# A change to a kernel

A Trainium2 kernel in raw Bass. Each change is traced through the code before it is run; then its result is given, and at the end why.

## The inputs

From the reference program:

~~~python
kernel_name = 'mk_early_fusion_d1_tok_img1024_r4_7d7561'
~~~

The reference program's inputs, by name, type and shape:

~~~text
x: float32 [32, 3, 224, 224]
txt: float32 [32, 128, 256]
L0_tok_W_embed: float32 [768, 256]
L0_tok_b_embed: float32 [256]
L0_tok_pos_embed: float32 [1, 196, 256]
L0_attn_Wq: float32 [8, 32, 32]
L0_attn_Wk: float32 [8, 32, 32]
L0_attn_Wv: float32 [8, 32, 32]
L0_attn_W1: float32 [256, 256]
L0_attn_W2: float32 [256, 256]
L0_attn_gn_w: float32 [256]
L0_attn_gn_b: float32 [256]
L0_ffn_gate_w: float32 [8, 256]
L0_ffn_w1: float32 [8, 256, 1024]
L0_ffn_w2: float32 [8, 1024, 256]
~~~

## The kernel

This version passes the check below. Parts that the changes do not touch are left out, as marked.

~~~python
from contextlib import ExitStack
import concourse.bass as bass
from concourse import mybir
F32 = mybir.dt.float32
F16 = mybir.dt.float16
U32 = mybir.dt.uint32
I32 = mybir.dt.int32
ALU = mybir.AluOpType
ACT = mybir.ActivationFunctionType
AX = mybir.AxisListType
RADD_MAX = bass.bass_isa.ReduceOp.max
P = 128
B = 32
SIDE, PATCH = 14, 16
CIN = 3
WPIX = SIDE * PATCH
NPATCH = SIDE * SIDE
NTXT = 128
S = NPATCH + NTXT
D = 256
DH = D // P
HEADS, HD = 8, 32
HPH = P // HD
HP = NPATCH // 2
CH = ((0, HP), (HP, HP), (NPATCH, NTXT))
NE, FF = 8, 1024
FO = FF // P
CAP = 2 * S // NE
G = 4
NG = B // G
SL = G * CAP
SC = ((0, 128), (128, 128), (256, SL - 256))
ROWS = NE * G
ROUNDS = (CAP + 7) // 8
NSENT = ROUNDS * 8 - CAP
RW = S + NSENT
EPS = 1e-5
JH = PATCH // 2
CI = CIN * PATCH
ES = CIN * PATCH * PATCH // P
EX = 2 * CI
LEFT = ES
XS = 2048.0
WP = DH * FF + FO * D
WH = DH * FF
DVE_PAIRS = (2,)
ACT_PAIRS = FO // 2 - len(DVE_PAIRS)
NPH = 12
C_DQ = 0
C_DK = C_DQ + DH * S
C_KD = C_DK + DH * S
C_MASK = C_KD + 2 * HEADS
C_BD = C_MASK + P
C_ID = C_BD + P
C_ROW = C_ID + P
C_ALL = C_ROW + 1
GAP = (0, 12, 2, 2, 4, 4, 4, 4, 16, 3, 14, 3)
GAP_LAST = 13
GAP_ROUTE = 3
GAP_ROUND = 4
PREP_AT = ((0, "reduce"), (1, "scales"), (2, "hi"), (4, "lo"), (5, "reduce"), (7, "scales"), (7, "hi"), (9, "lo"))
COST = {"gather": 0.648, "mm1": 6 * 0.324, "mm2": 12 * 0.256}
def expert_steps():
    def begin(e):
        return ([("mm1", e, 0), ("mm1", e, 1)] if e < NE else []) + \
            ([("gather", e + 1, hf) for hf in range(DH)] if e + 1 < NE else [])
    steps = [("gather", 0, hf) for hf in range(DH)] + begin(0)
    for e in range(NE):
        steps += [("mm1", e, f) for f in range(2, FO)] + begin(e + 1)
        steps += [("mm2", e, c, half) for c in range(3) for half in range(2)]
    return steps
def plan(attend, experts, prepare):
    front = []
    if attend:
        front = [(GAP[0], ("attn", 0, 0))]
        for s in range(G):
            for p in range(1, NPH):
                front.append((GAP_LAST if (s, p) == (G - 1, 10) else GAP[p], ("attn", s, p)))
                if p == 9 and s + 1 < G:
                    front.append((0, ("attn", s + 1, 0)))
# ... lines 81 to 101 left out
def build(nc, x, txt, We, be, pos, Wq, Wk, Wv, W1, W2, gnw, gnb, gate, w1, w2, const, out):
    ctx = ExitStack()
    with ctx:
        def sb(name, shape, dt=F32):
            return ctx.enter_context(nc.sbuf_tensor(name, shape, dt))
        sems = []
        def sem(name):
            h = ctx.enter_context(nc.semaphore(name))
            sems.append(h)
            return h
        wscr = nc.dram_tensor("w_split", (NE, 2, P, WP), F16, kind="Internal").ap()
        scr_x = [nc.dram_tensor(f"x_split{k}", (G * S, 2 * D), F16, kind="Internal").ap() for k in range(2)]
        scr_slot = nc.dram_tensor("choice_slot", (ROWS * CAP, 2), F32, kind="Internal").ap()
# ... lines 115 to 148 left out
        qT = sb("qT", [P, DH, S])
# ... lines 150 to 156 left out
        sq = sb("sq", [P, 3, D])
        ss = sb("ss", [P, 3 * HEADS])
        ssb = sb("ssb", [P, 3 * HEADS])
        rg = sb("rg", [P, 3 * HEADS])
        rn = xh
# ... lines 162 to 202 left out
        pa = ctx.enter_context(nc.psum_tensor("pa", [P, 4, 512], F32))
        pf = ctx.enter_context(nc.psum_tensor("pf", [P, 4, 512], F32))
# ... lines 205 to 215 left out
        (M_EMB, M_XT, M_QK, M_VK, M_GS, M_SA, M_SB, M_RET, M_RT, M_W2, M_X2T, M_RTR) = mm
# ... lines 217 to 219 left out
        c_scA, c_scB, c_sq, c_ss, c_ssb, c_rg, c_rn, c_oT, c_h2 = (
            sem("c_" + n) for n in ("scA", "scB", "sq", "ss", "ssb", "rg", "rn", "oT", "h2"))
# ... lines 222 to 231 left out
        def barrier():
            nc.sync.sem_clear(range(sems[0].num, sems[-1].num + 1))
            nc.all_engine_barrier(sem_only=True)
        def patches(t, j, c):
            rows = SIDE // 2
            return t[:, rows * c:rows * (c + 1), :].rearrange("p a (b j) -> p a b j", j=PATCH)[:, :, :, j]
        def load_image(sp, i, s):
            def rows(c, shift):
                return x[i, c].rearrange("(a i) w -> i a w", i=PATCH)[:, :, shift:WPIX]
            for half in range(2):
                for c in range(CIN):
                    q = CI * half + PATCH * c
                    sp.dma_start(xt[q:q + PATCH, :, 0:WPIX - JH * half], rows(c, JH * half)).then_inc(d_x, 16)
                q = EX + PATCH * half
                sp.dma_start(xt[q:q + PATCH, :, :], rows(half, 0)).then_inc(d_x, 16)
                sp.dma_start(xe[q:q + PATCH, :, 0:WPIX - JH * half], rows(2, JH * half)).then_inc(d_x, 16)
            sp.dma_start(h[:, s % 2, 2, :], txt[i]).then_inc(d_h[s % 2], 16)
        n_x = 16 * 2 * (CIN + 2)
        def take_left(act):
            def col(t, j):
                return t[EX:P, :, :].rearrange("p a (b j) -> p a b j", j=PATCH)[:, :, :, j:j + 2]
            act.copy(col(xt, 0), col(xt, LEFT))
            act.copy(col(xt, 2), col(xt, JH + LEFT))
            act.copy(col(xt, 4), col(xe, LEFT)).then_inc(c_xe, 1)
        with nc.Block(no_gpsimd_drain=True) as block:
            @block.sync
            def _(sp):
                sp.dma_start(cst[:, :], const).then_inc(d_setup, 16)
                sp.dma_start(posb[0:HP, :, :], pos[0].rearrange("(c p) d -> p c d", c=2)).then_inc(d_setup, 16)
                sp.dma_start(bebc[:, :], be.partition_broadcast(P)).then_inc(d_setup, 16)
                sp.dma_start(w1g[:, :, :], W1.rearrange("(h p) d -> p h d", h=DH)).then_inc(d_setup, 16)
# ... lines 263 to 282 left out
            def _(act):
                act.wait_ge(s_init, 3)
                for r in range(HPH):
                    a = slice(HD * r, HD * (r + 1))
                    for dst, w in ((wqb[a, :, a], Wq), (wkvb[a, :, 1, a], Wk), (wvraw[a, :, a], Wv)):
                        act.dma_start(dst, w.rearrange("(h r) d e -> r d h e", h=DH)[r]).then_inc(d_setup, 16)
                act.wait_ge(d_x, n_x)
                take_left(act)
            @block.gpsimd
            def _(pool):
                pool.memset(slot[:, :, :, :], 0.0).then_inc(s_pool, 1)
                pool.wait_ge(s_pool, 1)
            @block.vector
            def _(dve):
# ... lines 297 to 311 left out
                dve.tensor_scalar(w2g[:, :, :], w2g[:, :, :], 0.5, None, ALU.mult)
                dve.tensor_reduce(vsum[:, :], wvraw[:, :, :], AX.X, ALU.add).then_inc(s_v, 1)
                dve.wait_ge(s_v, 1)
                dve.tensor_scalar(vsum[:, :], vsum[:, :], -1.0 / HD, None, ALU.mult).then_inc(s_v, 1)
                dve.wait_ge(s_v, 2)
                for hf in range(DH):
# ... lines 318 to 320 left out
        def body(g, parity, attend, experts, prepare=False, more=True, ahead=True):
            steps = plan(attend, experts, prepare)
            def img(s):
                return g * G + s
            with nc.Block(no_gpsimd_drain=True) as block:
                @block.sync
                def _(sp):
                    def load_raw(n):
                        e = (n + 1) % NE
                        sp.dma_start(raw[n % 2][:, 0, :].rearrange("p (h f) -> p h f", h=DH),
                                     w1[e].rearrange("(h p) f -> p h f", h=DH)).then_inc(d_raw[n % 2], 16)
                        sp.dma_start(raw[n % 2][:, 1, :].rearrange("p (o d) -> p o d", o=FO),
                                     w2[e].rearrange("(o p) d -> p o d", o=FO)).then_inc(d_raw[n % 2], 16)
# ... lines 334 to 336 left out
                    for step in steps:
# ... lines 338 to 343 left out
                        if step[0] == "attn" and step[2] == 10:
# ... lines 345 to 348 left out
                            sp.dma_start(rows[0:NPATCH].rearrange("(c p) d -> p c d", c=2),
                                         xhl[0:HP, s % 2, 0:2, :, :].rearrange("p c k d -> p c (k d)"))\
                                .then_inc(d_xh[s % 2], 16)
                            sp.dma_start(rows[NPATCH:S],
                                         xhl[:, s % 2, 2, :, :].rearrange("p k d -> p (k d)")).then_inc(d_xh[s % 2], 16)
                        if step[0] == "attn" and step[2] == 9:
                            s = step[1]
                            sp.wait_ge(c_h2, s + 1)
                            rows = out[img(s)]
                            sp.dma_start(rows[0:NPATCH].rearrange("(c p) d -> p c d", c=2), h2[0:HP, s % 2, 0:2, :])\
                                .then_inc(d_out[s % 2], 16)
                            sp.dma_start(rows[NPATCH:S], h2[:, s % 2, 2, :]).then_inc(d_out[s % 2], 16)
                        if step[0] == "topk":
# ... lines 362 to 368 left out
                            with nc.allow_non_contiguous_dma(reason="two words per slot"):
                                for c, (k0, n) in enumerate(SC):
                                    sp.dma_start(slot[0:n, :, c, :], per[:, k0:k0 + n, :].rearrange("e k t -> k e t"))\
                                        .then_inc(d_tail, 16)
# ... lines 373 to 390 left out
                    if attend and ahead:
                        sp.wait_ge(d_x, n_x * G)
                        sp.wait_ge(d_h[0], 16 * (G // 2))
                    if experts and more:
                        for k in range(2):
                            sp.wait_ge(d_w[k][0], 16 * (NE // 2))
                @block.tensor
                def _(pe):
                    def embed(s):
                        if s:
                            pe.wait_ge(d_x, n_x * s)
                            pe.wait_ge(c_xe, s)
                            pe.wait_ge(c_oT, s)
                        for c in range(2):
                            for j in range(ES):
                                last = pe.matmul(pa[0:HP, 2, D * c:D * (c + 1)], patches(xt, j, c), we[:, j, :],
                                                 start=j == 0, stop=j == ES - 1)
                        last.then_inc(M_EMB, 1)
                    def turn(src, bank, pad):
                        for hf in range(DH):
                            for c, (t0, n) in enumerate(CH):
                                n, t0 = (P, P * c) if pad else (n, t0)
                                last = pe.transpose(pa[:, bank + hf, t0:t0 + n], src[0:n, c, P * hf:P * (hf + 1)],
                                                    ident[0:n, 0:n])
                        return last
                    def project_qk(s):
                        pe.wait_ge(c_xT, s + 1)
                        if s:
                            pe.wait_ge(c_lg, s)
                        for k in range(2):
                            for hf in range(DH):
                                lhs = wqb[:, hf, :] if k == 0 else wkvb[:, hf, 1, :]
                                last = pe.matmul(pa[:, 2 * k + hf, 0:S], lhs, xT[:, hf, :], start=True, stop=True)
                        last.then_inc(M_QK, 1)
                    def project_vk(s):
                        pe.wait_ge(c_q, s + 1)
                        for c, (t0, n) in enumerate(CH):
                            if c == 2:
                                pe.wait_ge(c_k, s + 1)
                            w = 2 if c < 2 else 1
                            bank = pa[0:n, c, :].rearrange("p (w h e) -> p w h e", w=2, h=DH)
                            for hf in range(DH):
                                last = pe.matmul(bank[:, 0:w, hf, :], xT[:, hf, t0:t0 + n], wkvb[:, hf, 0:w, :],
                                                 start=hf == 0, stop=True, skip_group_check=True)
                        last.then_inc(M_VK, 1)
                    def gated_state(s):
# ... lines 437 to 442 left out
                        pe.wait_ge(c_kt, s + 1)
                        for hf in range(DH):
                            for upto in range(2):
                                o = P * (2 * hf + upto)
                                for c in range(upto + 1):
                                    last = pe.matmul(pa[:, 0, o:o + P], kt[0:HP, c, P * hf:P * (hf + 1)],
                                                     v[0:HP, c, P * hf:P * (hf + 1)], start=c == 0, stop=c == upto)
                        last.then_inc(M_GS, 1)
                    def scores(c, place):
                        t0, n = CH[c]
                        for head in range(HEADS):
                            hf, r = head // HPH, head % HPH
                            a = slice(HD * r, HD * (r + 1))
                            o = 256 * place + P * hf
                            last = pe.matmul(pa[0:n, r, o:o + n], kT[a, hf, t0:t0 + n], qT[a, hf, t0:t0 + n],
                                             start=True, stop=True)
                        return last
                    def retain(s):
                        pe.wait_ge(c_scB, s + 1)
                        for c, (t0, n) in enumerate(CH):
                            o, bank = (D * c, 0) if c < 2 else (0, 1)
                            if c:
                                for hf in range(DH):
                                    pe.matmul(pa[0:n, bank, o + P * hf:o + P * (hf + 1)], qT[:, hf, t0:t0 + n],
                                              sbd[:, hf, c - 1, :], start=hf == 0, stop=False, skip_group_check=True)
                            for head in range(HEADS):
                                a = slice(HD * head, HD * (head + 1))
                                last = pe.matmul(pa[0:n, bank, o + HD * head:o + HD * (head + 1)],
                                                 sc[0:n, c, head, 0:n], v[0:n, c, a],
                                                 start=c == 0 and head == 0, stop=True, skip_group_check=True)
                        last.then_inc(M_RET, 1)
                    def mix(s):
                        pe.wait_ge(c_oT, s + 1)
                        for c, (t0, n) in enumerate(CH):
                            o, bank = (D * c, 0) if c < 2 else (0, 1)
                            for hf in range(DH):
                                last = pe.matmul(pa[0:n, bank, o:o + D], oT[:, hf, t0:t0 + n], w2g[:, hf, :],
                                                 start=hf == 0, stop=hf == DH - 1)
                        last.then_inc(M_W2, 1)
                    def attention(s, p):
                        if p == 0:
                            embed(s)
                        elif p == 1:
                            pe.wait_ge(c_xh, s + 1)
                            turn(xh, 1, False).then_inc(M_XT, 1)
                        elif p == 2:
                            project_qk(s)
                        elif p == 3:
                            project_vk(s)
                        elif p == 4:
                            gated_state(s)
                        elif p == 5:
                            pe.wait_ge(c_s2, s + 1)
                            pe.wait_ge(c_state, s + 1)
                            scores(0, 0)
                            scores(1, 1).then_inc(M_SA, 1)
                        elif p == 6:
                            pe.wait_ge(c_scA, s + 1)
                            scores(2, 0).then_inc(M_SB, 1)
                        elif p == 7:
                            retain(s)
                        elif p == 8:
                            pe.wait_ge(c_rn, s + 1)
                            turn(rn, 2, False).then_inc(M_RT, 1)
                        elif p == 9:
                            mix(s)
                        elif p == 10:
                            pe.wait_ge(c_xs, s + 1)
                            turn(xs, 0, True).then_inc(M_X2T, 1)
                        elif p == 11:
                            pe.wait_ge(c_x2T, s + 1)
                            for c in range(3):
                                for hf in range(DH):
                                    last = pe.matmul(pa[:, 3, NE * c:NE * (c + 1)], x2T[:, hf, P * c:P * (c + 1)],
                                                     gateT[:, hf, :], start=hf == 0, stop=hf == DH - 1)
                            last.then_inc(M_RTR, 1)
                    def gather(e, hf):
                        if hf == 0:
                            pe.wait_ge(d_gath[e % 2], 48 * (e // 2 + 1))
                        if e:
                            pe.wait_ge(c_gelu, FO * (e - 1) + hf + 1)
                        for part in range(2):
                            for c, (k0, n) in enumerate(SC):
                                o = D * part + P * hf
                                last = pe.transpose(turned[:, hf, part, k0:k0 + n], xg[0:n, e % 2, c, o:o + P],
                                                    ident16[0:n, 0:n])
                        last.then_inc(m_g, 1)
# ... lines 530 to 547 left out
                    def second(e, c, half):
# ... lines 549 to 553 left out
                        if half == 0 and 3 * e + c >= 2:
                            pe.wait_ge(c_y, 3 * e + c - 1)
                        bank = 2 + (3 * e + c) % 2
                        k = 3 * FO // 2 * half
                        for f in range(FO // 2 * half, FO // 2 * (half + 1)):
                            for hp, wp in ((0, 0), (0, 1), (1, 0)):
                                o = D * f
                                last = pe.matmul(pf[0:n, bank, 0:D], h1[:, e % 2, hp, f, k0:k0 + n],
                                                 wr[:, e % 2, 1, wp, o:o + D], start=k == 0, stop=k == 3 * FO - 1)
                                k += 1
                        if half:
                            last.then_inc(m_2, 1)
                    for step in steps:
# ... lines 567 to 574 left out
                        elif step[0] == "route":
                            pe.wait_ge(c_prob, 1)
                            for c, (t0, n) in enumerate(CH):
                                last = pe.transpose(pa[0:ROWS, 1, t0:t0 + n],
                                                    prob[0:n, c, :, :].rearrange("p e s -> p (e s)"), ident[0:n, 0:n])
                            last.then_inc(m_pT, 1)
                @block.scalar
                def _(act):
                    def load_weights(e, k):
                        if e >= NE and not more:
                            return
                        e = e % NE
                        act.dma_start(wr[:, e % 2, k, :, :].rearrange("p a b -> p (a b)"), wscr[e, k])\
                            .then_inc(d_w[k][e % 2], 16)
                    def attention(s, p):
                        if p == 1:
                            act.wait_ge(M_XT, s + 1)
                            act.copy(xT[:, :, :], pa[:, 1:3, 0:S]).then_inc(c_xT, 1)
                        elif p == 3:
                            act.wait_ge(M_VK, s + 1)
                            act.copy(v[0:HP, 0:2, :], pa[0:HP, 0:2, 0:D])
                            act.copy(v[:, 2, :], pa[:, 2, 0:D]).then_inc(c_v, 1)
                        elif p == 4:
                            act.wait_ge(M_GS, s + 1)
                            act.activation(th[:, :, :], pa[:, 2:4, 0:S], ACT.Tanh, scale=0.5).then_inc(c_th, 1)
                        elif p == 5 and (ahead or s + 1 < G):
                            act.wait_ge(d_x, n_x * (s + 1))
                            take_left(act)
                        elif p == 7:
                            act.wait_ge(M_RET, s + 1)
                            act.square(sq[0:HP, 0:2, :], pa[0:HP, 0, :].rearrange("p (c d) -> p c d", c=2))
                            act.square(sq[:, 2, :], pa[:, 1, 0:D]).then_inc(c_sq, 1)
                        elif p == 10:
                            act.wait_ge(c_xs, s + 1)
                            if s >= 2:
                                act.wait_ge(d_xh[s % 2], 32 * (s // 2))
                            act.copy(xhl[:, s % 2, :, 0, :], xs[:, :, :]).then_inc(c_hi, 1)
                            act.wait_ge(M_X2T, s + 1)
                            act.copy(x2T[:, :, :], pa[:, 0:2, 0:3 * P]).then_inc(c_x2T, 1)
                    if experts:
                        load_weights(1, 0)
                        load_weights(1, 1)
                    for step in steps:
                        if step[0] == "attn":
                            attention(*step[1:])
                        elif step[0] == "mm1":
                            e, f = step[1:]
                            m = FO * e + f
                            act.wait_ge(m_1, m + 1)
                            if m >= 4:
# ... lines 625 to 627 left out
                            if f == FO - 1 and e + 2 <= NE:
                                load_weights(e + 2, 0)
                            if f % 2 and f // 2 not in DVE_PAIRS:
                                act.wait_ge(c_gelu, m + 1)
                                if f == 1 and e >= 2:
# ... lines 633 to 662 left out
                def _(dve):
                    def normalise(src, stats, means, n, done, scale, out_, c_stats, c_means, c_scale):
                        for c in range(3):
                            last = dve.bn_stats(stats[:, c, :], src[:, c, :])
                        last.then_inc(c_stats, 1)
                        dve.wait_ge(c_stats, n)
# ... lines 669 to 673 left out
                        for c in range(3):
                            last = dve.tensor_scalar(out_[:, c, :], src[:, c, :], means[:, c, 0:1], scale[:, c:c + 1],
                                                     ALU.subtract, ALU.mult)
                        last.then_inc(done, 1)
                    def score_mask(s, c, place):
                        n = CH[c][1]
                        src = pa[0:n, :, 256 * place:256 * (place + 1)].rearrange("p r (h n) -> p r h n", h=2)[:, :, :, 0:n]
                        dst = sc[0:n, c, :, 0:n].rearrange("p (h r) n -> p r h n", h=2)
                        m = mask[0:n, 0:n].unsqueeze(1).unsqueeze(1).broadcast_to([n, HPH, 2, n])
                        return dve.tensor_tensor(dst, src, m, ALU.mult)
                    def attention(s, p):
                        if p == 0:
                            dve.wait_ge(M_EMB, s + 1)
                            if s:
                                dve.wait_ge(d_h[s % 2], 16 * (s // 2 + s % 2))
                            dve.tensor_tensor(h[0:HP, s % 2, 0:2, :],
                                              pa[0:HP, 2, :].rearrange("p (c d) -> p c d", c=2), posb[0:HP, :, :],
                                              ALU.add).then_inc(c_h, 1)
                            dve.wait_ge(c_h, s + 1)
                            normalise(h[:, s % 2, :, :], st, mv, s + 1, c_xh, rs, xh, c_st, c_mv, c_rs)
                        elif p == 2:
                            dve.wait_ge(M_QK, s + 1)
                            dve.tensor_tensor(qT[:, :, :], pa[:, 0:2, 0:S], dq, ALU.mult).then_inc(c_q, 1)
                            dve.tensor_tensor(kT[:, :, :], pa[:, 2:4, 0:S], dk, ALU.mult).then_inc(c_k, 1)
                        elif p == 3:
                            dve.wait_ge(c_v, s + 1)
                            dve.tensor_tensor(
                                kt[0:HP, :, :].rearrange("p c (h e) -> p c h e", h=HEADS),
                                pa[0:HP, 0:2, D:2 * D].rearrange("p c (h e) -> p c h e", h=HEADS),
                                kd[0:HP, :, :].unsqueeze(3).broadcast_to([HP, 2, HEADS, HD]), ALU.mult)\
                                .then_inc(c_kt, 1)
                        elif p == 4:
                            dve.wait_ge(M_GS, s + 1)
                            dve.tensor_tensor(sbd[:, :, :, :].rearrange("p h u e -> p (h u) e"),
                                              pa[:, 0, :].rearrange("p (k e) -> p k e", k=4),
                                              bd.unsqueeze(1).broadcast_to([P, 4, P]), ALU.mult).then_inc(c_state, 1)
                            dve.wait_ge(c_th, s + 1)
                            dve.scalar_tensor_tensor(s2[:, :, :], th[:, :, :], 1.0, pa[:, 2:4, 0:S], ALU.add, ALU.mult)\
                                .then_inc(c_s2, 1)
                        elif p == 5:
                            dve.wait_ge(M_SA, s + 1)
                            score_mask(s, 0, 0)
                            score_mask(s, 1, 1).then_inc(c_scA, 1)
                        elif p == 6:
                            dve.wait_ge(M_SB, s + 1)
                            score_mask(s, 2, 0).then_inc(c_scB, 1)
                        elif p == 7:
                            dve.wait_ge(c_sq, s + 1)
                            dve.tensor_reduce(ss[:, :], sq[:, :, :].rearrange("p c (h e) -> p (c h) e", h=HEADS),
                                              AX.X, ALU.add).then_inc(c_ss, 1)
                            dve.wait_ge(c_rg, s + 1)
                            r = rg[:, :].rearrange("p (c h) -> p c h", c=3)
                            dve.tensor_tensor(
                                rn[0:HP, 0:2, :].rearrange("p c (h e) -> p (c h) e", h=HEADS),
                                pa[0:HP, 0, :].rearrange("p (k e) -> p k e", e=HD),
                                rg[0:HP, 0:2 * HEADS].unsqueeze(2).broadcast_to([HP, 2 * HEADS, HD]), ALU.mult)
                            dve.tensor_tensor(
                                rn[:, 2, :].rearrange("p (h e) -> p h e", h=HEADS),
                                pa[:, 1, 0:D].rearrange("p (h e) -> p h e", h=HEADS),
                                rg[:, 2 * HEADS:3 * HEADS].unsqueeze(2).broadcast_to([P, HEADS, HD]), ALU.mult)\
                                .then_inc(c_rn, 1)
                        elif p == 8:
                            dve.wait_ge(M_RT, s + 1)
                            dve.wait_ge(c_s2b, s + 1)
                            for hf in range(DH):
                                last = dve.scalar_tensor_tensor(oT[:, hf, :], pa[:, 2 + hf, 0:S], gn[:, 0, hf:hf + 1],
                                                                s2b[:, hf, :], ALU.mult, ALU.add)
                            last.then_inc(c_oT, 1)
                        elif p == 9:
                            dve.wait_ge(M_W2, s + 1)
                            if s >= 2:
                                dve.wait_ge(d_out[s % 2], 32 * (s // 2))
                            dve.tensor_tensor(h2[0:HP, s % 2, 0:2, :],
                                              pa[0:HP, 0, :].rearrange("p (c d) -> p c d", c=2),
                                              h[0:HP, s % 2, 0:2, :], ALU.add)
                            dve.tensor_tensor(h2[:, s % 2, 2, :], pa[:, 1, 0:D], h[:, s % 2, 2, :], ALU.add)\
                                .then_inc(c_h2, 1)
                            dve.wait_ge(c_h2, s + 1)
                            if s:
# ... lines 753 to 759 left out
                    def softmax():
                        dve.wait_ge(c_lg, G)
                        over = lg[:, :, :, :].rearrange("p c e s -> p c s e")
                        dve.tensor_reduce(lmax[:, :, :], over, AX.X, ALU.max).then_inc(c_soft, 1)
                        dve.wait_ge(c_soft, 1)
                        dve.tensor_tensor(ldif[:, :, :, :], lg[:, :, :, :],
                                          lmax[:, :, :].unsqueeze(2).broadcast_to([P, 3, NE, G]), ALU.subtract)\
                            .then_inc(c_soft, 1)
                        dve.wait_ge(c_exp, 1)
                        dve.tensor_reduce(lsum[:, :, :], lexp[:, :, :, :].rearrange("p c e s -> p c s e"), AX.X, ALU.add)\
                            .then_inc(c_soft, 1)
                        dve.wait_ge(c_soft, 3)
                        dve.reciprocal(lrec[:, :, :], lsum[:, :, :]).then_inc(c_soft, 1)
                        dve.wait_ge(c_soft, 4)
                        dve.tensor_tensor(prob[:, :, :, :], lexp[:, :, :, :],
                                          lrec[:, :, :].unsqueeze(2).broadcast_to([P, 3, NE, G]), ALU.mult)\
                            .then_inc(c_prob, 1)
                    def choose(r):
                        if r < 0:
                            dve.wait_ge(m_pT, 1)
                            dve.tensor_copy(val[:, 0, 0:S], pa[0:ROWS, 1, 0:S]).then_inc(c_val, 1)
                            dve.wait_ge(c_val, 1)
                        else:
                            k = slice(8 * r, 8 * r + 8)
                            src, dst = val[:, 0 if r == 0 else 1, :], val[:, 1, :]
                            dve.max(top[:, k], src).then_inc(c_top, 1)
                            dve.wait_ge(c_top, 3 * r + 1)
                            dve.max_index(topi[:, k], top[:, k], src).then_inc(c_top, 1)
                            dve.match_replace(dst, top[:, k], src, -1.0).then_inc(c_top, 1)
                            dve.wait_ge(c_top, 3 * r + 3)
                    def chosen():
                        dve.tensor_copy(pack[:, :, 1], top[:, NSENT:]).then_inc(c_pick, 1)
                        dve.tensor_scalar(pack[:, :, 0].bitcast(U32), topi[:, NSENT:], rowbase, None, ALU.add)\
                            .then_inc(c_pick, 1)
                    def gathered(e, hf):
                        dve.wait_ge(m_g, DH * e + hf + 1)
                        dve.tensor_copy(xin[:, e % 2, hf, :, :], turned[:, hf, :, :]).then_inc(c_g, 1)
                    def split(e, f):
                        q, k = (FO * e + f) // 2, f // 2
                        hi, pair = h1[:, e % 2, 0, f - 1:f + 1, :], h1f[:, q % 2, :, :]
                        if k in DVE_PAIRS:
                            dve.wait_ge(c_gelu, 2 * q + 2)
                            dve.tensor_scalar(hi, pair, wsc[:, e, 1:2], None, ALU.mult).then_inc(c_hd, 1)
                            dve.wait_ge(c_hd, len(DVE_PAIRS) * e + DVE_PAIRS.index(k) + 1)
                        else:
                            dve.wait_ge(c_hh, ACT_PAIRS * e + k - sum(j < k for j in DVE_PAIRS) + 1)
                        dve.scalar_tensor_tensor(h1[:, e % 2, 1, f - 1:f + 1, :], pair, wsc[:, e, 1:2], hi,
                                                 ALU.mult, ALU.subtract).then_inc(c_hl, 1)
                    def prepare_reduce(n):
                        if n:
                            dve.wait_ge(p_amr, n)
                        dve.wait_ge(d_raw[n % 2], 32 * (n // 2 + 1))
                        dve.tensor_reduce(am[:, :], raw[n % 2], AX.X, ALU.max, apply_absolute_value=True)\
                            .then_inc(p_am, 1)
                    def prepare_scales(n):
# ... lines 815 to 824 left out
                        dve.wait_ge(p_sc, 4 * n + 3)
                        dve.tensor_scalar(wscale[:, :], pinv[:, :], 2.0 ** 14, None, ALU.mult)
                        dve.tensor_scalar(wsc[:, e, 0:1], pw[:, 0:1], 2.0 ** -14 / XS, None, ALU.mult)
                        dve.tensor_scalar(wsc[:, e, 1:2], pinv[:, 0:1], 2.0 ** 6, None, ALU.mult)
                        dve.scalar_tensor_tensor(wsc[:, e, 2:3], pw[:, 0:1], 2.0 ** -20, pw[:, 1:2], ALU.mult, ALU.mult)\
                            .then_inc(p_sc, 1)
                    def prepare_lo(n):
                        e = (n + 1) % NE
                        dve.wait_ge(p_sc, 4 * n + 4)
                        dve.wait_ge(p_hi, n + 1)
                        for k in range(2):
                            last = dve.scalar_tensor_tensor(wr[:, e % 2, k, 1, :], raw[n % 2][:, k, :],
                                                            wscale[:, k:k + 1], wr[:, e % 2, k, 0, :],
                                                            ALU.mult, ALU.subtract)
                        last.then_inc(p_lo, 1)
                    if experts:
                        dve.tensor_copy(slrow[:, :, :], slot[:, :, :, 0].bitcast(U32)).then_inc(c_slot, 1)
                        dve.tensor_scalar(slout[:, :, :], slot[:, :, :, 0].bitcast(U32), base[:, 0:1], None, ALU.add)\
                            .then_inc(c_slot, 1)
                        dve.tensor_tensor(gs[:, :, :], slot[:, :, :, 1],
                                          wsc[:, :, 2:3].broadcast_to([P, NE, 3]), ALU.mult).then_inc(c_slot, 1)
                        dve.wait_ge(c_slot, 2)
                        dve.tensor_scalar(base[:, :], base[:, :], float(G * S), None, ALU.add)
                    for step in steps:
                        if step[0] == "attn":
# ... lines 850 to 864 left out
                        elif step[0] == "lo":
                            prepare_lo(step[1])
                @block.gpsimd
                def _(pool):
                    def power(src, n, c_in, mid, c_mid, dst, c_out, width, mul):
                        pool.wait_ge(c_in, n)
                        pool.tensor_scalar(mid, src, mul, EPS, ALU.mult, ALU.add).then_inc(c_mid, 1)
                        pool.wait_ge(c_mid, n)
                        return pool.tensor_tensor(dst, mid, nhalf[:, 0:width], ALU.pow).then_inc(c_out, 1)
                    def attention(s, p):
                        if p == 0:
                            power(mv[:, :, 1], s + 1, c_mv, ve[:, :], c_ve, rs[:, :], c_rs, 3, 1.0)
                        elif p == 4:
                            pool.wait_ge(c_s2, s + 1)
                            for hf in range(DH):
                                last = pool.tensor_scalar(s2b[:, hf, :], s2[:, hf, :], gn[:, 1, hf:hf + 1], None, ALU.add)
                            last.then_inc(c_s2b, 1)
                        elif p == 7:
                            power(ss[:, :], s + 1, c_ss, ssb[:, :], c_ssb, rg[:, :], c_rg, 3 * HEADS, 1.0 / HD)
                        elif p == 9:
                            power(mv2[:, :, 1], s + 1, c_mv2, ve2[:, :], c_ve2, rs2[:, :], c_rs2, 3, 1.0)
                            pool.wait_ge(c_rs2, s + 1)
                            pool.tensor_scalar(rs2x[:, :], rs2[:, :], XS, 0.0, ALU.mult, ALU.add).then_inc(c_rs2x, 1)
                        elif p == 10:
                            pool.wait_ge(c_hi, s + 1)
                            pool.tensor_tensor(xhl[:, s % 2, :, 1, :], xs[:, :, :], xhl[:, s % 2, :, 0, :], ALU.subtract)\
                                .then_inc(c_lo, 1)
                    def fetch(e):
                        if e >= 2:
                            pool.wait_ge(m_g, DH * (e - 1))
                        for c, (k0, n) in enumerate(SC):
                            pool.indirect_dma_start(
                                out=xg[0:n, e % 2, c, :], out_offset=None, in_=scr_x[1 - parity],
                                in_offset=bass.IndirectOffsetOnAxis(ap=slrow[0:n, e, c:c + 1], axis=0))\
                                .then_inc(d_gath[e % 2], 16)
                    if experts:
                        pool.wait_ge(c_slot, 1)
                        fetch(0)
                        fetch(1)
                    for step in steps:
# ... lines 905 to 908 left out
                        elif step[0] == "mm2" and step[2:] == (2, 1):
# ... lines 910 to 913 left out
                            if e:
                                pool.wait_ge(d_scat, 48 * e)
                            for c, (k0, n) in enumerate(SC):
                                pool.indirect_dma_start(
                                    out=out_rows, out_offset=bass.IndirectOffsetOnAxis(ap=slout[0:n, e, c:c + 1], axis=0),
                                    in_=y[0:n, e % 2, c, :], in_offset=None, compute_op=ALU.add).then_inc(d_scat, 16)
                        elif step[0] == "reduce":
                            n = step[1]
# ... lines 922 to 932 left out
            barrier()
        body(0, 0, True, False, prepare=True)
        with nc.Fori(0, (NG - 2) // 2) as k:
            body(2 * k + 1, 1, True, True)
            body(2 * k + 2, 0, True, True)
        body(NG - 1, 1, True, True, ahead=False)
        body(NG, 0, False, True, more=False)
def constants():
    import numpy as np
    gamma = (1.0 - np.exp(np.linspace(np.log(1.0 / 512.0), np.log(1.0 / 32.0), HEADS))).astype(np.float32)
    gamma = gamma.astype(np.float64)
    t = np.zeros((P, C_ALL), np.float32)
    n, p = np.arange(S), np.arange(P)
    for hf in range(DH):
        per_row = gamma[HPH * hf + p // HD]
        t[:, C_DQ + S * hf:C_DQ + S * (hf + 1)] = per_row[:, None] ** n
        t[:, C_DK + S * hf:C_DK + S * (hf + 1)] = per_row[:, None] ** -n.astype(np.float64)
    for c in range(2):
        t[0:HP, C_KD + HEADS * c:C_KD + HEADS * (c + 1)] = gamma[None] ** -(HP * c + np.arange(HP, dtype=np.float64))[:, None]
    t[:, C_MASK:C_BD] = p[None] >= p[:, None]
    t[:, C_BD:C_ID] = p[None] // HD == p[:, None] // HD
    t[:, C_ID:C_ROW] = np.eye(P)
    t[0:ROWS, C_ROW] = S * (np.arange(ROWS) % G)
    return t
_INS = ["x", "txt", "L0_tok_W_embed", "L0_tok_b_embed", "L0_tok_pos_embed", "L0_attn_Wq", "L0_attn_Wk",
        "L0_attn_Wv", "L0_attn_W1", "L0_attn_W2", "L0_attn_gn_w", "L0_attn_gn_b", "L0_ffn_gate_w",
        "L0_ffn_w1", "L0_ffn_w2"]
def kernel(**inputs):
# ... lines 961 to 966 left out
    for name, a in [(n, inputs[n]) for n in _INS] + [("constants", constants())]:
        a = _np.ascontiguousarray(a)
        arrays[f"in_{name}_dram"] = a
        args.append(nc.dram_tensor(f"in_{name}_dram", a.shape, _mybir.dt.from_np(a.dtype), kind="ExternalInput").ap())
    args.append(nc.dram_tensor("out_dram", (B, S, D), F32, kind="ExternalOutput").ap())
# ... lines 972 to 975 left out
~~~

## The check

Each version is built for the chip and then run in the instruction-level simulator with its race detector on. The run must end, and the outputs must be finite and agree with the reference within bounds. A version can fail by a data race, a semaphore race, a deadlock, NaN or inf, wrong values, a read of memory that it has not written, or a refusal by the build. The simulator fills memory that was never written with NaN and refuses most reads of bytes that still belong to an earlier tile.

## Change 1, to the kernel above

~~~diff
--- before.py
+++ after.py
@@ -43,7 +43,7 @@
 XS = 2048.0
 WP = DH * FF + FO * D
 WH = DH * FF
-DVE_PAIRS = (2,)
+DVE_PAIRS = (3,)
 ACT_PAIRS = FO // 2 - len(DVE_PAIRS)
 NPH = 12
 C_DQ = 0
@@ -406,10 +406,10 @@
                                 last = pe.matmul(pa[0:HP, 2, D * c:D * (c + 1)], patches(xt, j, c), we[:, j, :],
                                                  start=j == 0, stop=j == ES - 1)
                         last.then_inc(M_EMB, 1)
-                    def turn(src, bank, pad):
+                    def turn(src, bank, pad, chunks=(0, 1, 2)):
                         for hf in range(DH):
-                            for c, (t0, n) in enumerate(CH):
-                                n, t0 = (P, P * c) if pad else (n, t0)
+                            for c in chunks:
+                                t0, n = (P * c, P) if pad else CH[c]
                                 last = pe.transpose(pa[:, bank + hf, t0:t0 + n], src[0:n, c, P * hf:P * (hf + 1)],
                                                     ident[0:n, 0:n])
                         return last
@@ -458,19 +458,21 @@
                                              start=True, stop=True)
                         return last
                     def retain(s):
-                        pe.wait_ge(c_scB, s + 1)
+                        pe.wait_ge(c_scA, 2 * s + 2)
                         for c, (t0, n) in enumerate(CH):
-                            o, bank = (D * c, 0) if c < 2 else (0, 1)
+                            if c == 2:
+                                pe.wait_ge(c_scB, s + 1)
                             if c:
                                 for hf in range(DH):
-                                    pe.matmul(pa[0:n, bank, o + P * hf:o + P * (hf + 1)], qT[:, hf, t0:t0 + n],
+                                    pe.matmul(pa[0:n, c, D + P * hf:D + P * (hf + 1)], qT[:, hf, t0:t0 + n],
                                               sbd[:, hf, c - 1, :], start=hf == 0, stop=False, skip_group_check=True)
                             for head in range(HEADS):
                                 a = slice(HD * head, HD * (head + 1))
-                                last = pe.matmul(pa[0:n, bank, o + HD * head:o + HD * (head + 1)],
+                                last = pe.matmul(pa[0:n, c, D + HD * head:D + HD * (head + 1)],
                                                  sc[0:n, c, head, 0:n], v[0:n, c, a],
                                                  start=c == 0 and head == 0, stop=True, skip_group_check=True)
-                        last.then_inc(M_RET, 1)
+                            if c:
+                                last.then_inc(M_RET, 1)
                     def mix(s):
                         pe.wait_ge(c_oT, s + 1)
                         for c, (t0, n) in enumerate(CH):
@@ -494,16 +496,18 @@
                         elif p == 5:
                             pe.wait_ge(c_s2, s + 1)
                             pe.wait_ge(c_state, s + 1)
-                            scores(0, 0)
+                            scores(0, 0).then_inc(M_SA, 1)
                             scores(1, 1).then_inc(M_SA, 1)
                         elif p == 6:
-                            pe.wait_ge(c_scA, s + 1)
+                            pe.wait_ge(c_scA, 2 * s + 1)
                             scores(2, 0).then_inc(M_SB, 1)
                         elif p == 7:
                             retain(s)
                         elif p == 8:
-                            pe.wait_ge(c_rn, s + 1)
-                            turn(rn, 2, False).then_inc(M_RT, 1)
+                            pe.wait_ge(c_rn, 2 * s + 1)
+                            turn(rn, 2, False, (0, 1))
+                            pe.wait_ge(c_rn, 2 * s + 2)
+                            turn(rn, 2, False, (2,)).then_inc(M_RT, 1)
                         elif p == 9:
                             mix(s)
                         elif p == 10:
@@ -601,9 +605,10 @@
                             act.wait_ge(d_x, n_x * (s + 1))
                             take_left(act)
                         elif p == 7:
-                            act.wait_ge(M_RET, s + 1)
-                            act.square(sq[0:HP, 0:2, :], pa[0:HP, 0, :].rearrange("p (c d) -> p c d", c=2))
-                            act.square(sq[:, 2, :], pa[:, 1, 0:D]).then_inc(c_sq, 1)
+                            act.wait_ge(M_RET, 2 * s + 1)
+                            act.square(sq[0:HP, 0:2, :], pa[0:HP, 0:2, D:2 * D]).then_inc(c_sq, 1)
+                            act.wait_ge(M_RET, 2 * s + 2)
+                            act.square(sq[:, 2, :], pa[:, 2, D:2 * D]).then_inc(c_sq, 1)
                         elif p == 10:
                             act.wait_ge(c_xs, s + 1)
                             if s >= 2:
@@ -711,27 +716,25 @@
                             dve.scalar_tensor_tensor(s2[:, :, :], th[:, :, :], 1.0, pa[:, 2:4, 0:S], ALU.add, ALU.mult)\
                                 .then_inc(c_s2, 1)
                         elif p == 5:
-                            dve.wait_ge(M_SA, s + 1)
-                            score_mask(s, 0, 0)
-                            score_mask(s, 1, 1).then_inc(c_scA, 1)
+                            for c in range(2):
+                                dve.wait_ge(M_SA, 2 * s + c + 1)
+                                score_mask(s, c, c).then_inc(c_scA, 1)
                         elif p == 6:
                             dve.wait_ge(M_SB, s + 1)
                             score_mask(s, 2, 0).then_inc(c_scB, 1)
                         elif p == 7:
-                            dve.wait_ge(c_sq, s + 1)
-                            dve.tensor_reduce(ss[:, :], sq[:, :, :].rearrange("p c (h e) -> p (c h) e", h=HEADS),
-                                              AX.X, ALU.add).then_inc(c_ss, 1)
-                            dve.wait_ge(c_rg, s + 1)
-                            r = rg[:, :].rearrange("p (c h) -> p c h", c=3)
-                            dve.tensor_tensor(
-                                rn[0:HP, 0:2, :].rearrange("p c (h e) -> p (c h) e", h=HEADS),
-                                pa[0:HP, 0, :].rearrange("p (k e) -> p k e", e=HD),
-                                rg[0:HP, 0:2 * HEADS].unsqueeze(2).broadcast_to([HP, 2 * HEADS, HD]), ALU.mult)
-                            dve.tensor_tensor(
-                                rn[:, 2, :].rearrange("p (h e) -> p h e", h=HEADS),
-                                pa[:, 1, 0:D].rearrange("p (h e) -> p h e", h=HEADS),
-                                rg[:, 2 * HEADS:3 * HEADS].unsqueeze(2).broadcast_to([P, HEADS, HD]), ALU.mult)\
-                                .then_inc(c_rn, 1)
+                            for k, (c0, c1, n) in enumerate(((0, 2, HP), (2, 3, NTXT))):
+                                dve.wait_ge(c_sq, 2 * s + k + 1)
+                                dve.tensor_reduce(ss[:, HEADS * c0:HEADS * c1],
+                                                  sq[:, c0:c1, :].rearrange("p c (h e) -> p (c h) e", h=HEADS),
+                                                  AX.X, ALU.add).then_inc(c_ss, 1)
+                            for k, (c0, c1, n) in enumerate(((0, 2, HP), (2, 3, NTXT))):
+                                dve.wait_ge(c_rg, 2 * s + k + 1)
+                                dve.tensor_tensor(
+                                    rn[0:n, c0:c1, :].rearrange("p c (h e) -> p c h e", h=HEADS),
+                                    pa[0:n, c0:c1, D:2 * D].rearrange("p c (h e) -> p c h e", h=HEADS),
+                                    rg[0:n, HEADS * c0:HEADS * c1].rearrange("p (c h) -> p c h", h=HEADS)
+                                    .unsqueeze(3).broadcast_to([n, c1 - c0, HEADS, HD]), ALU.mult).then_inc(c_rn, 1)
                         elif p == 8:
                             dve.wait_ge(M_RT, s + 1)
                             dve.wait_ge(c_s2b, s + 1)
@@ -880,7 +883,9 @@
                                 last = pool.tensor_scalar(s2b[:, hf, :], s2[:, hf, :], gn[:, 1, hf:hf + 1], None, ALU.add)
                             last.then_inc(c_s2b, 1)
                         elif p == 7:
-                            power(ss[:, :], s + 1, c_ss, ssb[:, :], c_ssb, rg[:, :], c_rg, 3 * HEADS, 1.0 / HD)
+                            for k, (a, b) in enumerate(((0, 2 * HEADS), (2 * HEADS, 3 * HEADS))):
+                                power(ss[:, a:b], 2 * s + k + 1, c_ss, ssb[:, a:b], c_ssb, rg[:, a:b], c_rg,
+                                      b - a, 1.0 / HD)
                         elif p == 9:
                             power(mv2[:, :, 1], s + 1, c_mv2, ve2[:, :], c_ve2, rs2[:, :], c_rs2, 3, 1.0)
                             pool.wait_ge(c_rs2, s + 1)
~~~

### Trace

1. Hunks, in order.
 - `DVE_PAIRS = (3,)`: the pair of `h1` whose high half DVE makes moves from k=2 to k=3; `ACT_PAIRS` stays 3.
 - `turn`: gains `chunks`; a tuple replaces `enumerate(CH)`.
 - `retain`: waits `c_scA` 2s+2 first and `c_scB` only at c=2; output moves from banks 0, 1 to bank c, columns 256..511; `M_RET` counts two per image.
 - PE p=5, 6, 8: `M_SA` counts two; chunk 2 scores wait for `c_scA` 2s+1; `turn(rn)` is split on `c_rn`.
 - ACT p=7: two squares, two `c_sq`, on `M_RET` 2s+1 and 2s+2.
 - DVE p=5, 7: one mask per `M_SA`; two reduces into slices of `ss`; two `rn` multiplies.
 - GpSimd p=7: two `power` calls on `ss`, `ssb`, `rg` slices.

2. `DVE_PAIRS`. For e=0, f=7: q=3, k=3, so DVE waits `c_gelu` 8, writes `hi`, increments `c_hd` and waits for 1. ACT pairs k=0, 1, 2 give `c_hh` waits 1, 2, 3; for e=1 they are 4, 5, 6. At e=7 the DVE pair waits `c_gelu` 64 and `c_hd` 8. The counts match `ACT_PAIRS * e + k - sum(...) + 1`. `second` and the reuse wait at `m >= 4` are partly left out and stay unjudged.

3. `turn`. With pad, chunk c gives t0=128c, n=128, as before. Without pad it gives CH[c]: (0,98), (98,98), (196,128). The split call covers chunks 0 and 1 in banks 2 and 3, columns 0..195, then chunk 2 in columns 196..323. This is the same set of writes in another order. All of them are transposes, so nothing accumulates.

4. Accumulation flags in `retain`. At c=0, head 0 has start in bank 0 and heads 1..7 find cleared bits and overwrite. At c=1, hf=0 has start in bank 1, hf=1 overwrites, and the heads then add. At c=2 the same happens in bank 2. The Trainium skill states that `first_mm` clears bits over the whole bank, not data. Score data in columns 0..255 therefore survives, and no other accumulation group is open there. Values hold.

5. Addresses in `retain`. Chunk 1 scores sat in columns 256..511 of banks 0..3. Are they still needed at c=0? `pe.wait_ge(c_scA, 2 * s + 2)` holds until both masks have been read (s=0: 2; s=1: 4; s=3: 8). Chunk 2 scores use columns 0..255. Byte ranges are disjoint; this address suspicion closes.

6. Count chains at p=7. At s=0: `M_RET` 1 leads to `c_sq` 1, a reduce of `ss[:, 0:16]`, `c_ss` 1, `c_ssb` 1, `c_rg` 1, then `rn` chunks 0 and 1 and `c_rn` 1. The second branch uses 2 throughout. At s=1 the values are 3 and 4; at s=3, 7 and 8. DVE runs both reduces before waiting for `c_rg`; the second needs `M_RET` 2, which needs `c_scA` 2 and `c_scB` 1, already issued by DVE at p=5 and p=6. There is no cycle. Each semaphore is raised by one engine in queue order, and every wait value names a single increment.

7. Could the split reduce read unwritten bytes? `sq[:, 0:2, :]` includes partitions 98..127, which the squares do not write. The former `sq[:, :, :]` read the same bytes under the same name; the initialisation is in lines not printed, and this change moves no writer of them. The PSUM multiply reads `pa[0:98, 0:2, 256:512]` and `pa[:, 2, 256:512]`, exactly what `retain` wrote. The operand has four dims, [n, c, 8, 32], one PSUM tensor input and one SBUF input: legal for VectorE.

8. PSUM banks at p=5. `scores(0, 0).then_inc(M_SA, 1)` now releases DVE at `M_SA` 2s+1. Chunk 0 lies in banks r=0..3, partitions 0..97, columns 0..255. PE goes straight on to `scores(1, 1)`, which writes banks 0..3, partitions 0..97, columns 256..511. DVE meanwhile runs `score_mask(s, 0, 0)`, reading `pa[0:98, :, 0:256]` in all four banks. Does anything order them? DVE's wait covers only chunk 0, and PE waits on nothing between the two calls. They share bank and quadrants without sharing bytes. The Trainium skill says that a TensorE write and a VectorE read of one bank and quadrant raise `PSUM_COLLISION` even at disjoint columns, and that PSUM must be guarded by bank × quadrant. Formerly the single `M_SA` came after both score calls. No remaining line orders this pair.

9. p=6. `pe.wait_ge(c_scA, 2 * s + 1)` lets `scores(2, 0)` write banks 0..3, columns 0..255, once mask 0 is done. `score_mask(s, 1, 1)` may still be reading columns 256..511 of those banks. Formerly `c_scA` s+1 followed both masks. This is a second unordered pair; for s=0 the wait is 1 while the mask under way gives 2.

10. p=7. `retain` enters c=0 at `c_scA` 2 and writes bank 0; c=1 writes bank 1. `score_mask(s, 2, 0)` reads banks 0..3 and finishes at `c_scB` 1, which PE awaits only at c=2. This is another pair in banks 0 and 1. The ACT squares are better placed: banks 0 and 1 are read while PE writes bank 2. Yet the second square, on ACT in bank 2, can run only after `M_RET` 2, with no PE write in bank 2 until `c_rn` allows it, so that one closes.

11. p=8. `pe.wait_ge(c_rn, 2 * s + 1)` releases transposes into bank 2, columns 0..195, while DVE's second multiply reads `pa[:, 2, 256:512]` and ends at `c_rn` 2s+2. It is the same kind of overlap in bank 2. The bytes of chunk 2's transposes (196..323) are guarded by the second `c_rn` wait.

12. Does the unchanged code share a bank between engines in this way? In p=3 DVE waits `c_v` before reading columns 256..511 of banks 0 and 1, although ACT reads only columns 0..255 and the data was ready at `M_VK`. Those printed lines keep engines apart by bank. The changed lines give that up in four places.

13. Later reuse. `mix` overwrites banks 0 and 1 after `c_oT`, behind all `rn` reads on DVE. `embed(s + 1)` takes bank 2 behind `c_oT`. Both close.

14. Weighing. Arithmetic, counts and byte ranges hold, and no hang appears. The fault met first is in image 0 of the first body: PE's `scores(1, 1)` against DVE's `score_mask(0, 0, 0)` in banks 0..3, unordered on every schedule. The p=6, p=7 and p=8 pairs follow. The forecast is a PSUM bank conflict reported as a data race. The remaining doubt is whether the detector compares banks or only bytes; judged by bytes alone, the version would pass.

Verdict before the run: it fails with a data race (chance of passing: 32 in 100).

### Result

The version failed with a data race.

~~~text
PsumBankConflict: PSUM bank conflict (core 0): DVE READ(pa) and the earlier PE WRITE(pa) both use PSUM bank 0, partitions 0-31, and nothing orders them: the earlier instruction is PE instruction #51 and engine DVE is only synchronized with PE instructions through #46.
Prior Instruction I-365 :  PE Matmult out=[dt.float32@pa_set+384:[[2048, 98], [1, 98]]] in=[dt.float32@qT_set+422:[[648, 32], [1, 98]], dt.float32@kT_set+422:[[648, 32], [1, 98]]] start_tensor_calc=True stop_tensor_calc=True tile_size=(32, 128) tile_position=(0, 0) 
Current Instruction I-1002 : DVE TensorTensor wait:S[mm_scoresA]>=1 out=[dt.float32@sc_set:[[3072, 98], [128, 4], [512, 2], [1, 98]]] in=[dt.float32@pa_set:[[2048, 98], [512, 4], [128, 2], [1, 98]], dt.float32@cst_set+1312:[[1697, 98], [0, 4], [0, 2], [1, 98]]] op=AluOpType.mult  update:S[c_scA]++1
~~~

## Why change 1 failed

Another version passed the same check. Against the failing version:

~~~diff
--- before.py
+++ after.py
@@ -458,17 +458,16 @@
                                              start=True, stop=True)
                         return last
                     def retain(s):
-                        pe.wait_ge(c_scA, 2 * s + 2)
+                        pe.wait_ge(c_scB, s + 1)
                         for c, (t0, n) in enumerate(CH):
-                            if c == 2:
-                                pe.wait_ge(c_scB, s + 1)
+                            bank, o = (0, D * c) if c < 2 else (1, 0)
                             if c:
                                 for hf in range(DH):
-                                    pe.matmul(pa[0:n, c, D + P * hf:D + P * (hf + 1)], qT[:, hf, t0:t0 + n],
+                                    pe.matmul(pa[0:n, bank, o + P * hf:o + P * (hf + 1)], qT[:, hf, t0:t0 + n],
                                               sbd[:, hf, c - 1, :], start=hf == 0, stop=False, skip_group_check=True)
                             for head in range(HEADS):
                                 a = slice(HD * head, HD * (head + 1))
-                                last = pe.matmul(pa[0:n, c, D + HD * head:D + HD * (head + 1)],
+                                last = pe.matmul(pa[0:n, bank, o + HD * head:o + HD * (head + 1)],
                                                  sc[0:n, c, head, 0:n], v[0:n, c, a],
                                                  start=c == 0 and head == 0, stop=True, skip_group_check=True)
                             if c:
@@ -496,10 +495,10 @@
                         elif p == 5:
                             pe.wait_ge(c_s2, s + 1)
                             pe.wait_ge(c_state, s + 1)
-                            scores(0, 0).then_inc(M_SA, 1)
+                            scores(0, 0)
                             scores(1, 1).then_inc(M_SA, 1)
                         elif p == 6:
-                            pe.wait_ge(c_scA, 2 * s + 1)
+                            pe.wait_ge(c_scA, s + 1)
                             scores(2, 0).then_inc(M_SB, 1)
                         elif p == 7:
                             retain(s)
@@ -606,9 +605,9 @@
                             take_left(act)
                         elif p == 7:
                             act.wait_ge(M_RET, 2 * s + 1)
-                            act.square(sq[0:HP, 0:2, :], pa[0:HP, 0:2, D:2 * D]).then_inc(c_sq, 1)
+                            act.square(sq[0:HP, 0:2, :], pa[0:HP, 0, :].rearrange("p (c d) -> p c d", c=2)).then_inc(c_sq, 1)
                             act.wait_ge(M_RET, 2 * s + 2)
-                            act.square(sq[:, 2, :], pa[:, 2, D:2 * D]).then_inc(c_sq, 1)
+                            act.square(sq[:, 2, :], pa[:, 1, 0:D]).then_inc(c_sq, 1)
                         elif p == 10:
                             act.wait_ge(c_xs, s + 1)
                             if s >= 2:
@@ -716,9 +715,9 @@
                             dve.scalar_tensor_tensor(s2[:, :, :], th[:, :, :], 1.0, pa[:, 2:4, 0:S], ALU.add, ALU.mult)\
                                 .then_inc(c_s2, 1)
                         elif p == 5:
-                            for c in range(2):
-                                dve.wait_ge(M_SA, 2 * s + c + 1)
-                                score_mask(s, c, c).then_inc(c_scA, 1)
+                            dve.wait_ge(M_SA, s + 1)
+                            score_mask(s, 0, 0)
+                            score_mask(s, 1, 1).then_inc(c_scA, 1)
                         elif p == 6:
                             dve.wait_ge(M_SB, s + 1)
                             score_mask(s, 2, 0).then_inc(c_scB, 1)
@@ -732,7 +731,7 @@
                                 dve.wait_ge(c_rg, 2 * s + k + 1)
                                 dve.tensor_tensor(
                                     rn[0:n, c0:c1, :].rearrange("p c (h e) -> p c h e", h=HEADS),
-                                    pa[0:n, c0:c1, D:2 * D].rearrange("p c (h e) -> p c h e", h=HEADS),
+                                    pa[0:n, k, 0:D * (c1 - c0)].rearrange("p (c h e) -> p c h e", h=HEADS, e=HD),
                                     rg[0:n, HEADS * c0:HEADS * c1].rearrange("p (c h) -> p c h", h=HEADS)
                                     .unsqueeze(3).broadcast_to([n, c1 - c0, HEADS, HD]), ALU.mult).then_inc(c_rn, 1)
                         elif p == 8:
~~~

In the failing version `scores(0, 0).then_inc(M_SA, 1)` releases DVE once chunk 0 is done, and PE goes straight on to `scores(1, 1)` with no wait between. At s=0 DVE passes `wait:S[mm_scoresA]>=1` and runs `score_mask(s, 0, 0)`, reading columns 0..255 of banks 0 to 3 on 98 partitions. PE #51 writes at `pa_set+384`. That is 256·1 + 128·1 in bank 0, so r=0, hf=1: head 4 of `scores(1, 1)`. DVE is synchronized only through #46, the eighth matmul of `scores(0, 0)`; head 4 is five later. The bytes are disjoint, but bank 0 and partitions 0-31 are shared.

The repair's bare `scores(0, 0)`, with the only increment on `scores(1, 1)`, and DVE's `M_SA, s + 1` remove the pair: both score sets are complete before either mask reads. This cures it. The sibling overlaps go with `c_scA, s + 1` after both masks, `c_scB, s + 1` ahead of `retain`, and chunk 2's result moved from bank 2 to bank 1.

The rule is stated by the message and by the Trainium skill's PSUM page, which guards PSUM by bank × quadrant. That page measured `PSUM_COLLISION`, status 1004 and wrong read data on trn2 even at disjoint columns, so a chip would be harmed if the accesses overlap; this kernel on a chip is not run.

The trace in hindsight. The forecast was right. Step 8 decided it and named the reported pair.

Step 12 is false: "The changed lines give that up in four places". There are five. `M_RET` 2s+1 needs no `c_scB`, so ACT's first square reads banks 0 and 1 while DVE's `score_mask(s, 2, 0)` may still read banks 0 to 3. Step 10 called the squares "better placed" and missed this; the PSUM page counts ScalarE and VectorE reads as colliding.

The result settles step 14's doubt: the detector compares banks. The overlaps of steps 9, 10 and 11 are not run, and the passing version has none of them, nor the fifth. Step 2 left `second` and the reuse wait open, and step 7 left the initialisation of `sq` to left-out lines.

To carry over. When one semaphore increment after several PSUM writes is split so that a reader starts earlier, list the banks and 32-partition quadrants that every engine touches from that point to the next wait, reads against reads included. Disjoint columns do not separate them.
